# A change to a kernel

A Trainium2 kernel in raw Bass. Each change is traced through the code before it is run; then its result is given, and at the end why.

## The inputs

The reference program's inputs, by name, type and shape:

~~~text
dense_ctx: float32 [1024, 16]
ids: int32 [1024, 32]
tbl_0: float32 [12500, 16]
tbl_1: float32 [1250, 16]
tbl_2: float32 [12500, 16]
tbl_3: float32 [125000, 16]
tbl_4: float32 [12500, 16]
tbl_5: float32 [1250, 16]
tbl_6: float32 [1250, 16]
tbl_7: float32 [1000, 16]
tbl_8: float32 [1000, 16]
tbl_9: float32 [1250, 16]
tbl_10: float32 [12500, 16]
tbl_11: float32 [12500, 16]
tbl_12: float32 [125000, 16]
tbl_13: float32 [125000, 16]
tbl_14: float32 [1250, 16]
tbl_15: float32 [12500, 16]
tbl_16: float32 [12500, 16]
tbl_17: float32 [125000, 16]
tbl_18: float32 [1250, 16]
tbl_19: float32 [1000, 16]
tbl_20: float32 [1000, 16]
tbl_21: float32 [125000, 16]
tbl_22: float32 [125000, 16]
tbl_23: float32 [125000, 16]
tbl_24: float32 [125000, 16]
tbl_25: float32 [1000, 16]
tbl_26: float32 [12500, 16]
tbl_27: float32 [125000, 16]
tbl_28: float32 [12500, 16]
tbl_29: float32 [1250, 16]
tbl_30: float32 [125000, 16]
tbl_31: float32 [1000, 16]
W_top1: float32 [208, 512]
b_top1: float32 [512]
W_top2: float32 [512, 256]
b_top2: float32 [256]
W_top3: float32 [256, 1]
L0_rec_W0: float32 [32, 32, 64]
L0_rec_W1: float32 [32, 64, 64]
L0_rec_W2: float32 [32, 64, 64]
~~~

## The kernel

This version passes the check below.

~~~python
from contextlib import ExitStack
from itertools import islice
import concourse.bass as bass
from concourse import mybir
F32 = mybir.dt.float32
I32 = mybir.dt.int32
ALU = mybir.AluOpType
ACT = mybir.ActivationFunctionType
AX_X = mybir.AxisListType.X
P = 128
BATCH = 1024
FIELDS = 32
DIM = 16
MAPS = 64
DENSE = 16
HID1, HID2 = 512, 256
ROWS = [12500, 1250, 12500, 125000, 12500, 1250, 1250, 1000, 1000, 1250, 12500, 12500, 125000, 125000, 1250,
        12500, 12500, 125000, 1250, 1000, 1000, 125000, 125000, 125000, 125000, 1000, 12500, 125000, 12500,
        1250, 125000, 1000]
COLS = BATCH * DIM
HALF = 512
PAIR = 2 * HALF
ROWS_OF = [32, 32] + [64] * 15
STEPS = len(ROWS_OF)
FIRST_ROW = [sum(ROWS_OF[:s]) for s in range(STEPS + 1)]
QUART = P // FIELDS
GATHERS_OF = [n // QUART for n in ROWS_OF]
GATHERS = max(GATHERS_OF)
TILES = FIELDS * MAPS // P
SHIFT = [13, 14, 15, 16] + list(range(1, 13))
LOW = 4
GROUP = 2
BLOCK = 2 * PAIR
X0_ROWS = FIELDS + max(SHIFT)
RING_COLUMNS = 24 * PAIR
RING = 4
POOL_RING = 4
POOL_OF = {0: (0, 0), 1: (0, 0), 2: (2, 3), STEPS - 2: (5, 4), STEPS - 1: (5, 4)}
POOL_COUNT = [POOL_OF.get(s, (3, 3)) for s in range(STEPS)]
POOL_BEFORE = {0: [], 2: [3, 5], 3: [2, 3, 5], 4: [2, 3, 4, 5], 5: [2, 3, 4, 5, 5]}
GATHERED_FIRST = 54
GATHERS_AFTER = {1: [1, 1, 8], 2: [1, 1, 4]}
MORE_GATHERS = {(2, 1): [1, 9]}
AHEAD = {0: (12, 16)}
def width(s):
    return DIM * ROWS_OF[s]
def half(s):
    return width(s) // 2
def pool_tiles(s, l):
    return list(range(TILES - POOL_COUNT[s][l - 1], TILES)) if l else []
def groups_of(s, l):
    tiles = list(range(TILES - POOL_COUNT[s][l - 1])) if l else list(range(LOW))
    return [tiles[i:i + GROUP] for i in range(0, len(tiles), GROUP)]
STAGES = [(0, 0)] + [x for s in range(STEPS) for x in ((s, 1), (s + 1, 0), (s, 2)) if x[0] < STEPS]
NUMBER = {x: n for n, x in enumerate(STAGES)}
def before(x):
    return sum(len(groups_of(*y)) for y in STAGES[:NUMBER[x]])
def after(x):
    return before(x) + len(groups_of(*x))
def pool_before(x):
    return sum(len(pool_tiles(*y)) for y in STAGES[:NUMBER[x]])
def pool_after(x):
    return pool_before(x) + len(pool_tiles(*x))
LAST = STEPS - 1
CHUNKS = [(0, 5), (5, 9), (9, 13), (13, 16), (16, 17)]
FINAL = len(CHUNKS) - 1
FIRST_A, FIRST_B, SECOND_A, SECOND_B, THIRD = range(5)
PIECES = {}
for c, (_, end) in enumerate(CHUNKS[:FINAL]):
    for piece in (FIRST_A, FIRST_B, SECOND_A, SECOND_B, THIRD):
        PIECES.setdefault(end + min(piece, CHUNKS[c + 1][1] - end - 1), []).append((c, piece))
CHUNK_ROWS = [FIRST_ROW[end] - FIRST_ROW[a] for a, end in CHUNKS]
CHUNK_B = max(CHUNK_ROWS)
def runs(c):
    a, end = CHUNKS[c]
    cuts = [a] + [s for s in range(a + 1, end) if ROWS_OF[s] != ROWS_OF[s - 1]] + [end]
    return list(zip(cuts, cuts[1:]))
def inputs_after(c):
    return sum(2 * 3 * len(runs(i)) for i in range(c + 1)) - (2 if c == FINAL else 0)
H1_TILES, H2_TILES = HID1 // P, HID2 // P
SIGNALS_OF_CHUNK = 5
PIECES_OF_CHUNK = H1_TILES + H2_TILES + 1
def taken_before(s):
    return sum(2 if piece in (FIRST_A, FIRST_B) else 1 for i in range(s) for _, piece in PIECES.get(i, []))
def summed2_after(s):
    return FIRST_ROW[min(s + 1, LAST)] // 2 + (1 if s == LAST else 0)
def copies_after(s, l):
    return 4 * sum(1 for i in range(s + 1) if pool_tiles(i, l + 1))
def first_column(s, j):
    return TILES * DIM * FIRST_ROW[s] + width(s) * j
def tile_columns(s, j, count=1):
    at = first_column(s, j) % RING_COLUMNS
    return slice(at, at + width(s) * count)
def moved(s):
    return BLOCK // width(s)
def landed(s, j):
    return 16 * sum(1 for i in range(s % 2, s + 1, 2) if TILES // moved(i) > j // moved(s))
def last_in_place(s, j):
    a = first_column(s, j) - RING_COLUMNS
    found = [(i, t) for i in range(s + 1) for t in range(TILES)
             if a < first_column(i, t) + width(i) and first_column(i, t) < a + BLOCK]
    by_pool = [x for x in found if x[1] in pool_tiles(x[0], 2)]
    by_vector = [x for x in found if x not in by_pool]
    return by_vector[-1:], by_pool[-1:]
def rows_at(s):
    return X0_ROWS * DIM * FIRST_ROW[s]
def cin_tower_kernel(nc, table, ids, id_offset, dense_t, w0_a, w0_b, w0_sq, w1, w2,
                     wt1_a, wt1_b, bt1, wt2, bt2, wt3, x0_rows, out):
    with ExitStack() as ctx:
        def sb(name, shape, dt=F32):
            return ctx.enter_context(nc.sbuf_tensor(name, shape, dt))
        def psum(name, shape):
            return ctx.enter_context(nc.psum_tensor(name, shape, F32))
        def sem(name):
            return ctx.enter_context(nc.semaphore(name))
        ids_sb = sb("ids_sb", [P, BATCH // QUART], I32)
        off_sb = sb("off_sb", [P, 1], I32)
        row_sb = sb("row_sb", [P, BATCH // QUART], I32)
        emb = sb("emb", [P, 2, GATHERS * DIM])
        w0s_sb = sb("w0s_sb", [P, LOW, MAPS])
        wsq_sb = sb("wsq_sb", [P, MAPS])
        w1_sb = sb("w1_sb", [P, TILES, MAPS])
        w2_sb = sb("w2_sb", [P, TILES, MAPS])
        x0g = sb("x0g", [P, PAIR])
        x0bc = sb("x0bc", [P, RING_COLUMNS])
        prod = sb("prod", [P, RING, GROUP, PAIR])
        squares = sb("squares", [P, PAIR])
        pool_prod = sb("pool_prod", [P, POOL_RING, PAIR])
        x1_sb = sb("x1_sb", [P, PAIR])
        x2_sb = sb("x2_sb", [P, PAIR])
        relu = sb("relu", [P, 3, HALF])
        z = sb("z", [P, 3, BATCH // 2])
        zt_a = sb("zt_a", [P, CHUNK_B])
        zt_b = sb("zt_b", [MAPS + DENSE, BATCH])
        wt1a_sb = sb("wt1a_sb", [P, HID1])
        wt1b_sb = sb("wt1b_sb", [MAPS + DENSE, HID1])
        wt2_sb = sb("wt2_sb", [P, H1_TILES, HID2])
        h1 = sb("h1", [P, H1_TILES, CHUNK_B])
        h2 = sb("h2", [P, H2_TILES, CHUNK_B])
        y_sb = sb("y_sb", [1, CHUNK_B])
        wt3_sb = sb("wt3_sb", [P, HID2 // P])
        bt1_sb = sb("bt1_sb", [P, HID1 // P])
        bt2_sb = sb("bt2_sb", [P, HID2 // P])
        w0a_in = pool_prod[:, 0, 0:LOW * MAPS].rearrange("p (t k) -> p t k", k=MAPS)
        w0b_in = pool_prod[:, 1, 0:LOW * MAPS].rearrange("p (t k) -> p t k", k=MAPS)
        wsq_in = pool_prod[:, 2, 0:MAPS]
        y_ps = [psum(f"y{i}_ps", [P, HALF]) for i in range(2)]
        x1_ps = psum("x1_ps", [P, 2, HALF])
        x2_ps = psum("x2_ps", [P, 2, HALF])
        x0g_ps = psum("x0g_ps", [P, 2, HALF])
        final_ps = [x0g_ps[:, 0, :], x0g_ps[:, 1, :], x1_ps[:, 0, :], x1_ps[:, 1, :]]
        ids_in = sem("ids_in")
        weights_in = sem("weights_in")
        mlp_in = sem("mlp_in")
        rows_done = sem("rows_done")
        gathered = [sem(f"gathered{i}") for i in range(2)]
        scratch_out = [sem(f"scratch_out{i}") for i in range(2)]
        x0g_in = sem("x0g_in")
        bc_in = [[sem(f"bc_in{i}_{g}") for g in range(TILES // GROUP)] for i in range(2)]
        w0_ready = sem("w0_ready")
        x0g_placed = sem("x0g_placed")
        squared = sem("squared")
        squares_used = sem("squares_used")
        products = sem("products")
        products_used = sem("products_used")
        pool_products = sem("pool_products")
        pool_products_used = sem("pool_products_used")
        spread_done = [sem(f"spread{l}_done") for l in range(2)]
        copied = [sem(f"copied{l}") for l in range(2)]
        relu_done = [sem(f"relu{l}_done") for l in range(3)]
        summed = [sem(f"summed{l}") for l in range(3)]
        zt_ready = sem("zt_ready")
        zt_last = sem("zt_last")
        mlp_mm = sem("mlp_mm")
        mlp_act = sem("mlp_act")
        stored = sem("stored")
        def y_bank(x):
            return y_ps[NUMBER[x] % 2]
        block = ctx.enter_context(nc.Block())
        @block.sync
        def _(sp):
            def store_rows(s):
                turn, c = s % 2, DIM * GATHERS_OF[s]
                sp.wait_ge(gathered[turn], 16 * sum(GATHERS_OF[turn:s + 1:2]))
                for a, b in ((0, FIELDS), (FIELDS, X0_ROWS)):
                    rows = bass.AP(x0_rows.tensor, rows_at(s) + a * width(s), [[c, QUART * (b - a)], [1, c]])
                    sp.dma_start(rows, emb[0:QUART * (b - a), turn, 0:c]).then_inc(scratch_out[turn], 16)
            def load_x0g(s):
                sp.wait_ge(scratch_out[s % 2], 32 * (s // 2 + 1))
                if s > 0:
                    sp.wait_ge(x0g_placed, s)
                    sp.wait_ge(squared, s)
                rows = bass.AP(x0_rows.tensor, rows_at(s),
                               [[width(s), FIELDS], [QUART * width(s), QUART], [1, width(s)]])
                sp.dma_start(x0g[:, 0:width(s)], rows).then_inc(x0g_in, 16)
            def wait_free(s, j):
                by_vector, by_pool = last_in_place(s, j)
                for i, t in by_vector:
                    sp.wait_ge(products, before((i, 2)) + t // GROUP + 1)
                for i, t in by_pool:
                    sp.wait_ge(pool_products, pool_before((i, 2)) + pool_tiles(i, 2).index(t) + 1)
            def load_tiles(s):
                store_at, load_at = AHEAD.get(s, (TILES, TILES))
                for j in range(0, TILES + 1, moved(s)):
                    if s + 1 < STEPS:
                        if j == store_at:
                            store_rows(s + 1)
                        if j == load_at:
                            load_x0g(s + 1)
                    if j == TILES:
                        break
                    wait_free(s, j)
                    rows = bass.AP(x0_rows.tensor, rows_at(s) + SHIFT[j] * width(s),
                                   [[width(s), FIELDS], [0, QUART], [1, BLOCK]])
                    sp.dma_start(x0bc[:, tile_columns(s, j, moved(s))], rows
                                 ).then_inc(bc_in[s % 2][j // moved(s)], 16)
            sp.dma_start(ids_sb[:], ids).then_inc(ids_in, 16)
            sp.dma_start(off_sb[:], id_offset).then_inc(ids_in, 16)
            for dst, src in ((w0a_in, w0_a), (w0b_in, w0_b), (wsq_in, w0_sq), (w1_sb[:], w1), (w2_sb[:], w2)):
                sp.dma_start(dst, src).then_inc(weights_in, 16)
            store_rows(0)
            load_x0g(0)
            for s in range(STEPS):
                load_tiles(s)
                for dst, src in {2: ((wt1a_sb[:], wt1_a),),
                                 3: ((wt1b_sb[:], wt1_b), (wt3_sb[:], wt3), (bt1_sb[:], bt1), (bt2_sb[:], bt2)),
                                 4: ((wt2_sb[:], wt2), (zt_b[MAPS:, :], dense_t))}.get(s, ()):
                    sp.dma_start(dst, src).then_inc(mlp_in, 16)
            sp.wait_ge(stored, 16 * len(CHUNKS))
        @block.gpsimd
        def _(pool):
            all_gathers = iter([(s, n) for s in range(STEPS) for n in range(GATHERS_OF[s])])
            def gather(count):
                for s, n in islice(all_gathers, count):
                    turn, at = s % 2, FIRST_ROW[s] // QUART + n
                    if n == 0 and s >= 2:
                        pool.wait_ge(scratch_out[turn], 32 * (s // 2))
                    pool.indirect_dma_start(emb[:, turn, DIM * n:DIM * (n + 1)], None, table,
                                            bass.IndirectOffsetOnAxis(row_sb[:, at:at + 1], 0)
                                            ).then_inc(gathered[turn], 16)
            def layer(s, l, x):
                if not pool_tiles(s, l):
                    return
                gathers = MORE_GATHERS.get((s, l), GATHERS_AFTER[l])
                pool.wait_ge(copied[l - 1], copies_after(s, l - 1))
                for k, j in enumerate(pool_tiles(s, l)):
                    pool.wait_ge(bc_in[s % 2][j // moved(s)], landed(s, j))
                    n = pool_before((s, l)) + k
                    if n >= POOL_RING:
                        pool.wait_ge(pool_products_used, n - POOL_RING + 1)
                    pool.tensor_tensor(pool_prod[:, n % POOL_RING, 0:width(s)], x0bc[:, tile_columns(s, j)],
                                       x[:, 0:width(s)], ALU.mult).then_inc(pool_products, 1)
                    if k < len(gathers):
                        gather(gathers[k])
            pool.wait_ge(ids_in, 32)
            for cols in (slice(0, GATHERS_OF[0]), slice(GATHERS_OF[0], BATCH // QUART)):
                pool.tensor_tensor(row_sb[:, cols], ids_sb[:, cols],
                                   off_sb[:].to_broadcast([P, cols.stop - cols.start]), ALU.add).then_inc(rows_done, 1)
            pool.wait_ge(rows_done, 1)
            gather(GATHERS_OF[0])
            pool.wait_ge(rows_done, 2)
            gather(GATHERED_FIRST - GATHERS_OF[0])
            pool.wait_ge(w0_ready, 2)
            for s in range(STEPS):
                layer(s, 1, x1_sb)
                layer(s, 2, x2_sb)
        @block.vector
        def _(dve):
            def product(s, n, group, x, h=None):
                if n >= RING and h != 1:
                    dve.wait_ge(products_used, n - RING + 1)
                count = len(group)
                halves = slice(0, 2) if h is None else slice(h, h + 1)
                tiles = x0bc[:, tile_columns(s, group[0], count)].rearrange("p (t c) -> p t c", t=count)
                out, left = (t.rearrange("p t (h c) -> p t h c", h=2)[:, :, halves, :]
                             for t in (prod[:, n % RING, 0:count, 0:width(s)], tiles))
                right = x[:, halves, 0:half(s)].unsqueeze(1).to_broadcast(list(left.shape))
                made = dve.tensor_tensor(out, left, right, ALU.mult)
                if h != 0:
                    made.then_inc(products, 1)
            def layer0(s):
                dve.wait_ge(x0g_placed, s + 1)
                for g, group in enumerate(groups_of(s, 0)):
                    dve.wait_ge(bc_in[s % 2][group[0] // moved(s)], landed(s, group[0]))
                    product(s, before((s, 0)) + g, group, x0g_ps)
            def layer(s, l, x):
                for g, group in enumerate(groups_of(s, l)):
                    if l == 1:
                        dve.wait_ge(bc_in[s % 2][group[0] // moved(s)], landed(s, group[0]))
                    n = before((s, l)) + g
                    if g == 0:
                        for h in range(2):
                            dve.wait_ge(spread_done[l - 1], 4 * s + 2 * h + 2)
                            product(s, n, group, x, h)
                    else:
                        product(s, n, group, x)
            def sums(s, l):
                if l == 2:
                    dve.wait_ge(relu_done[2], summed2_after(LAST))
                else:
                    dve.wait_ge(relu_done[l], s + 1)
                dve.tensor_reduce(z[:, l, FIRST_ROW[s] // 2:FIRST_ROW[s + 1] // 2],
                                  relu[:, l, 0:half(s)].rearrange("p (b d) -> p b d", d=DIM), AX_X,
                                  ALU.add).then_inc(summed[l], 1)
            def last_input():
                dve.wait_ge(summed[2], 1)
                for h in range(2):
                    rows = ROWS_OF[LAST] // 2
                    at = FIRST_ROW[LAST] + rows * h
                    dve.tensor_copy(zt_b[0:MAPS, at:at + rows],
                                    z[MAPS * h:MAPS * (h + 1), 2, FIRST_ROW[LAST] // 2:]).then_inc(zt_last, 1)
            dve.wait_ge(weights_in, 16 * 5)
            dve.tensor_tensor(w0s_sb[:], w0a_in, w0b_in, ALU.add).then_inc(w0_ready, 1)
            dve.tensor_scalar(wsq_sb[:], wsq_in, 1.0 / QUART, None, ALU.mult).then_inc(w0_ready, 1)
            layer0(0)
            for s in range(STEPS):
                layer(s, 1, x1_ps)
                if s < LAST:
                    layer0(s + 1)
                sums(s, 0)
                layer(s, 2, x2_ps)
                sums(s, 1)
            sums(LAST, 2)
            last_input()
        @block.scalar
        def _(act):
            def place_x0g(s):
                act.wait_ge(x0g_in, 16 * (s + 1))
                if s > 0:
                    act.wait_ge(products, after((s - 1, 0)))
                taken = taken_before(s - 1)
                if taken > 0:
                    act.wait_ge(mlp_act, taken)
                act.activation(x0g_ps[:, :, 0:half(s)], x0g[:, 0:width(s)].rearrange("p (h c) -> p h c", h=2),
                               ACT.Copy).then_inc(x0g_placed, 1)
            def square(s):
                if s > 0:
                    act.wait_ge(squares_used, s)
                act.activation(squares[:, 0:width(s)], x0g[:, 0:width(s)], ACT.Square).then_inc(squared, 1)
            def finish(s, l, x=None, x_sb=None):
                ps = y_bank((s, l))
                act.wait_ge(products_used, after((s, l)))
                if x is not None:
                    for h in range(2):
                        for copy in range(2):
                            act.activation(x[MAPS * copy:MAPS * (copy + 1), h, 0:half(s)],
                                           ps[MAPS * h:MAPS * (h + 1), 0:half(s)], ACT.Relu
                                           ).then_inc(spread_done[l], 1)
                if l == 2 and s < LAST:
                    for b in range(ROWS_OF[s] // 2):
                        cols, at = slice(DIM * b, DIM * (b + 1)), FIRST_ROW[s] // 2 + b
                        act.activation(relu[:, l, cols], ps[:, cols], ACT.Relu,
                                       accum_out=z[:, l, at:at + 1]).then_inc(relu_done[l], 1)
                    return
                if s > 0 and l < 2:
                    act.wait_ge(summed[l], s)
                act.activation(relu[:, l, 0:half(s)], ps[:, 0:half(s)], ACT.Relu).then_inc(relu_done[l], 1)
                if x is not None and pool_tiles(s, l + 1):
                    act.wait_ge(relu_done[l], s + 1)
                    for h in range(2):
                        for copy in range(2):
                            act.activation(x_sb[MAPS * copy:MAPS * (copy + 1), half(s) * h:half(s) * (h + 1)],
                                           relu[MAPS * h:MAPS * (h + 1), l, 0:half(s)], ACT.Copy
                                           ).then_inc(copied[l], 1)
            def mlp_input(c, layers):
                first = FIRST_ROW[CHUNKS[c][0]]
                for l in layers:
                    if l == 2:
                        act.wait_ge(relu_done[2], summed2_after(CHUNKS[c][1] - 1))
                    else:
                        act.wait_ge(summed[l], CHUNKS[c][1])
                    for a, end in runs(c):
                        rows = slice(FIRST_ROW[a], FIRST_ROW[end])
                        dst = zt_b[0:MAPS, rows] if l == 2 else (
                            zt_a[MAPS * l:MAPS * (l + 1), rows.start - first:rows.stop - first])
                        dst = dst.rearrange("p (s h b) -> p s h b", s=end - a, h=2)
                        for h in range(2):
                            src = z[MAPS * h:MAPS * (h + 1), l, rows.start // 2:rows.stop // 2]
                            act.activation(dst[:, :, h, :], src.rearrange("p (s b) -> p s b", s=end - a),
                                           ACT.Copy).then_inc(zt_ready, 1)
            def hidden1(c, j, signal, ps):
                act.wait_ge(mlp_mm, SIGNALS_OF_CHUNK * c + signal)
                act.activation(h1[:, j, 0:CHUNK_ROWS[c]], ps, ACT.Relu, bias=bt1_sb[:, j:j + 1]).then_inc(mlp_act, 1)
            def hidden2(c, j, signal, ps):
                act.wait_ge(mlp_mm, SIGNALS_OF_CHUNK * c + signal)
                act.activation(h2[:, j, 0:CHUNK_ROWS[c]], ps, ACT.Relu, bias=bt2_sb[:, j:j + 1]).then_inc(mlp_act, 1)
            def output(c, signal, ps):
                n, first = CHUNK_ROWS[c], FIRST_ROW[CHUNKS[c][0]]
                act.wait_ge(mlp_mm, SIGNALS_OF_CHUNK * c + signal)
                if c > 0:
                    act.wait_ge(stored, 16 * c)
                act.activation(y_sb[:, 0:n], ps, ACT.Copy).then_inc(mlp_act, 1)
                act.wait_ge(mlp_act, PIECES_OF_CHUNK * (c + 1))
                act.dma_start(out[first:first + n, :].rearrange("b o -> o b"), y_sb[:, 0:n]).then_inc(stored, 16)
            def take(c, piece):
                n = CHUNK_ROWS[c]
                if piece in (FIRST_A, FIRST_B):
                    for j in range(2):
                        hidden1(c, 2 * piece + j, piece + 1, x0g_ps[:, piece, CHUNK_B * j:CHUNK_B * j + n])
                elif piece in (SECOND_A, SECOND_B):
                    j = piece - SECOND_A
                    hidden2(c, j, piece + 1, x0g_ps[:, j, 0:n])
                else:
                    output(c, piece + 1, x0g_ps[0:1, 1, 0:n])
            def last_chunk():
                n = CHUNK_ROWS[FINAL]
                for j in range(H1_TILES):
                    hidden1(FINAL, j, j + 1, final_ps[j][:, 0:n])
                for j in range(H2_TILES):
                    hidden2(FINAL, j, H1_TILES + j + 1, final_ps[j][:, 0:n])
                output(FINAL, H1_TILES + H2_TILES + 1, final_ps[2][0:1, 0:n])
            place_x0g(0)
            square(0)
            finish(0, 0, x1_ps, x1_sb)
            for s in range(STEPS):
                for c, piece in PIECES.get(s, []):
                    if piece == FIRST_A:
                        mlp_input(c, range(3))
                if s < LAST:
                    place_x0g(s + 1)
                    square(s + 1)
                finish(s, 1, x2_ps, x2_sb)
                if s < LAST:
                    finish(s + 1, 0, x1_ps, x1_sb)
                for c, piece in PIECES.get(s, []):
                    take(c, piece)
                if s == LAST:
                    mlp_input(FINAL, range(2))
                finish(s, 2)
            last_chunk()
        @block.tensor
        def _(pe):
            def contract(s, ps, w, moving, first, final):
                for h in range(2):
                    made = pe.matmul(ps[MAPS * h:MAPS * (h + 1), 0:half(s)], w,
                                     moving[:, half(s) * h:half(s) * (h + 1)], start=first, stop=final)
                return made
            def wait_bank(x):
                n = NUMBER[x]
                if n >= 2:
                    s, l = STAGES[n - 2]
                    pe.wait_ge(relu_done[l], summed2_after(s) if l == 2 else s + 1)
            def keep_going(x, count):
                for _ in range(count):
                    pe.matmul(y_bank(x)[0:MAPS, :], w1_sb[:, 0, :], w2_sb[:, 0:HALF // MAPS, :], start=True, stop=True)
            def layer0(s):
                wait_bank((s, 0))
                ps = y_bank((s, 0))
                pe.wait_ge(squared, s + 1)
                contract(s, ps, wsq_sb[:], squares[:], True, False).then_inc(squares_used, 1)
                groups = groups_of(s, 0)
                for g, group in enumerate(groups):
                    n = before((s, 0)) + g
                    pe.wait_ge(products, n + 1)
                    for i, t in enumerate(group):
                        made = contract(s, ps, w0s_sb[:, t, :], prod[:, n % RING, i, :], False, t == LOW - 1)
                    made.then_inc(products_used, 1)
            def layer(s, l, w, between={}):
                wait_bank((s, l))
                ps = y_bank((s, l))
                groups, tiles = groups_of(s, l), pool_tiles(s, l)
                for g, group in enumerate(groups):
                    for c, piece in between.get(g, []):
                        mlp(c, piece)
                    for k, t in enumerate(tiles):
                        if POOL_BEFORE[len(tiles)][k] == g:
                            n = pool_before((s, l)) + k
                            pe.wait_ge(pool_products, n + 1)
                            contract(s, ps, w[:, t, :], pool_prod[:, n % POOL_RING, :], False,
                                     False).then_inc(pool_products_used, 1)
                    n = before((s, l)) + g
                    pe.wait_ge(products, n + 1)
                    last = g == len(groups) - 1
                    for i, t in enumerate(group):
                        made = contract(s, ps, w[:, t, :], prod[:, n % RING, i, :], g == i == 0,
                                        last and i == len(group) - 1)
                    made.then_inc(products_used, 1)
            def mlp(c, piece):
                n, first = CHUNK_ROWS[c], FIRST_ROW[CHUNKS[c][0]]
                if piece in (FIRST_A, FIRST_B):
                    if piece == FIRST_A:
                        pe.wait_ge(zt_ready, inputs_after(c))
                        if c > 0:
                            pe.wait_ge(mlp_act, PIECES_OF_CHUNK * c)
                    for j in range(2):
                        ps = x0g_ps[:, piece, CHUNK_B * j:CHUNK_B * j + n]
                        out_f = slice(P * (2 * piece + j), P * (2 * piece + j + 1))
                        pe.matmul(ps, wt1a_sb[:, out_f], zt_a[:, 0:n], start=True, stop=False)
                        made = pe.matmul(ps, wt1b_sb[:, out_f], zt_b[:, first:first + n], start=False, stop=True)
                elif piece in (SECOND_A, SECOND_B):
                    j = piece - SECOND_A
                    pe.wait_ge(mlp_act, PIECES_OF_CHUNK * c + H1_TILES)
                    for k in range(H1_TILES):
                        made = pe.matmul(x0g_ps[:, j, 0:n], wt2_sb[:, k, P * j:P * (j + 1)],
                                         h1[:, k, 0:n], start=k == 0, stop=k == H1_TILES - 1)
                else:
                    pe.wait_ge(mlp_act, PIECES_OF_CHUNK * c + H1_TILES + H2_TILES)
                    for k in range(H2_TILES):
                        made = pe.matmul(x0g_ps[0:1, 1, 0:n], wt3_sb[:, k:k + 1], h2[:, k, 0:n], start=k == 0,
                                         stop=k == H2_TILES - 1)
                made.then_inc(mlp_mm, 1)
            def last_chunk():
                n, b = ROWS_OF[LAST], slice(FIRST_ROW[LAST], BATCH)
                pe.wait_ge(zt_ready, inputs_after(FINAL))
                pe.wait_ge(mlp_act, PIECES_OF_CHUNK * FINAL)
                for j in range(H1_TILES):
                    pe.matmul(final_ps[j][:, 0:n], wt1a_sb[:, P * j:P * (j + 1)], zt_a[:, 0:n], start=True, stop=False)
                pe.wait_ge(zt_last, 2)
                for j in range(H1_TILES):
                    pe.matmul(final_ps[j][:, 0:n], wt1b_sb[:, P * j:P * (j + 1)], zt_b[:, b], start=False,
                              stop=True).then_inc(mlp_mm, 1)
                pe.wait_ge(mlp_act, PIECES_OF_CHUNK * FINAL + H1_TILES)
                for j in range(H2_TILES):
                    for k in range(H1_TILES):
                        made = pe.matmul(final_ps[j][:, 0:n], wt2_sb[:, k, P * j:P * (j + 1)], h1[:, k, 0:n],
                                         start=k == 0, stop=k == H1_TILES - 1)
                    made.then_inc(mlp_mm, 1)
                pe.wait_ge(mlp_act, PIECES_OF_CHUNK * FINAL + H1_TILES + H2_TILES)
                for k in range(H2_TILES):
                    made = pe.matmul(final_ps[2][0:1, 0:n], wt3_sb[:, k:k + 1], h2[:, k, 0:n], start=k == 0,
                                     stop=k == H2_TILES - 1)
                made.then_inc(mlp_mm, 1)
            pe.wait_ge(weights_in, 16 * 5)
            pe.wait_ge(w0_ready, 2)
            pe.wait_ge(scratch_out[0], 32)
            keep_going((0, 0), 5)
            layer0(0)
            keep_going((0, 1), 2)
            for s in range(STEPS):
                layer(s, 1, w1_sb)
                if s < LAST:
                    layer0(s + 1)
                between = {}
                for c, piece in PIECES.get(s, []):
                    if c == piece == 0:
                        pe.wait_ge(mlp_in, 16 * 7)
                    if piece == THIRD:
                        between.setdefault(4, []).append((c, piece))
                    elif piece in (SECOND_A, SECOND_B) and (c, FIRST_B) in PIECES[s]:
                        between.setdefault(2, []).append((c, piece))
                    else:
                        mlp(c, piece)
                layer(s, 2, w2_sb, between)
            last_chunk()
def kernel(**inputs):
    import numpy as np
    import concourse.bacc as bacc
    from concourse.bass_utils import run_bass_kernel_spmd
    get = {k: np.asarray(v) for k, v in inputs.items()}
    w0 = get["L0_rec_W0"]
    p = np.arange(P)[:, None]
    left = (p // QUART + np.array(SHIFT)[None, :]) % FIELDS
    maps = np.broadcast_to(p % MAPS, left.shape)
    right = np.broadcast_to((p // QUART + QUART * (p % QUART)) % FIELDS, left.shape)
    low, other = left[:, :LOW], right[:, :LOW]
    twice = (low - other) % FIELDS == FIELDS // 2
    offsets = np.concatenate([[0], np.cumsum(ROWS)[:-1]]).astype(np.int32)
    arrays = {
        "table": np.concatenate([get[f"tbl_{f}"] for f in range(FIELDS)], axis=0),
        "ids": np.concatenate([get["ids"].T[:, FIRST_ROW[s]:FIRST_ROW[s + 1]].reshape(P, -1) for s in range(STEPS)],
                              axis=1),
        "id_offset": np.repeat(offsets, QUART)[:, None],
        "dense_t": get["dense_ctx"].T,
        "w0_a": w0[low, other],
        "w0_b": np.where(twice[:, :, None], np.zeros_like(w0[0, 0]), w0[other, low]),
        "w0_sq": w0[right[:, 0], right[:, 0]],
        "w1": get["L0_rec_W1"][left, maps],
        "w2": get["L0_rec_W2"][left, maps],
        "wt1_a": get["W_top1"][0:P],
        "wt1_b": get["W_top1"][P:],
        "bt1": get["b_top1"].reshape(HID1 // P, P).T,
        "wt2": get["W_top2"].reshape(HID1 // P, P, HID2).transpose(1, 0, 2),
        "bt2": get["b_top2"].reshape(HID2 // P, P).T,
        "wt3": get["W_top3"].reshape(HID2 // P, P).T,
    }
    arrays = {k: np.ascontiguousarray(a) for k, a in arrays.items()}
    nc = bacc.Bacc("TRN2", target_bir_lowering=False, num_devices=1)
    args = [nc.dram_tensor(k, a.shape, mybir.dt.from_np(a.dtype), kind="ExternalInput").ap()
            for k, a in arrays.items()]
    x0_rows = nc.dram_tensor("x0_rows", [X0_ROWS * COLS], F32, kind="Internal").ap()
    out = nc.dram_tensor("out", [BATCH, 1], F32, kind="ExternalOutput").ap()
    cin_tower_kernel(nc, *args, x0_rows, out)
    r = run_bass_kernel_spmd(nc, [arrays], core_ids=[0])
    return r.results[0]["out"]
~~~

## The check

Each version is built for the chip and then run in the instruction-level simulator with its race detector on. The run must end, and the outputs must be finite and agree with the reference within bounds. A version can fail by a data race, a semaphore race, a deadlock, NaN or inf, wrong values, a read of memory that it has not written, or a refusal by the build. The simulator fills memory that was never written with NaN and refuses most reads of bytes that still belong to an earlier tile.

## Change 1, to the kernel above

~~~diff
--- before.py
+++ after.py
@@ -82,10 +82,8 @@
 PIECES_OF_CHUNK = H1_TILES + H2_TILES + 1
 def taken_before(s):
     return sum(2 if piece in (FIRST_A, FIRST_B) else 1 for i in range(s) for _, piece in PIECES.get(i, []))
-def summed2_after(s):
-    return FIRST_ROW[min(s + 1, LAST)] // 2 + (1 if s == LAST else 0)
 def copies_after(s, l):
-    return 4 * sum(1 for i in range(s + 1) if pool_tiles(i, l + 1))
+    return sum(1 for i in range(s + 1) if pool_tiles(i, l + 1))
 def first_column(s, j):
     return TILES * DIM * FIRST_ROW[s] + width(s) * j
 def tile_columns(s, j, count=1):
@@ -129,6 +127,7 @@
         x1_sb = sb("x1_sb", [P, PAIR])
         x2_sb = sb("x2_sb", [P, PAIR])
         relu = sb("relu", [P, 3, HALF])
+        spare = sb("spare", [P, HALF])
         z = sb("z", [P, 3, BATCH // 2])
         zt_a = sb("zt_a", [P, CHUNK_B])
         zt_b = sb("zt_b", [MAPS + DENSE, BATCH])
@@ -169,6 +168,7 @@
         copied = [sem(f"copied{l}") for l in range(2)]
         relu_done = [sem(f"relu{l}_done") for l in range(3)]
         summed = [sem(f"summed{l}") for l in range(3)]
+        act_summed1 = sem("act_summed1")
         zt_ready = sem("zt_ready")
         zt_last = sem("zt_last")
         mlp_mm = sem("mlp_mm")
@@ -290,15 +290,12 @@
                     n = before((s, l)) + g
                     if g == 0:
                         for h in range(2):
-                            dve.wait_ge(spread_done[l - 1], 4 * s + 2 * h + 2)
+                            dve.wait_ge(spread_done[l - 1], 2 * s + h + 1)
                             product(s, n, group, x, h)
                     else:
                         product(s, n, group, x)
             def sums(s, l):
-                if l == 2:
-                    dve.wait_ge(relu_done[2], summed2_after(LAST))
-                else:
-                    dve.wait_ge(relu_done[l], s + 1)
+                dve.wait_ge(relu_done[l], s + 1)
                 dve.tensor_reduce(z[:, l, FIRST_ROW[s] // 2:FIRST_ROW[s + 1] // 2],
                                   relu[:, l, 0:half(s)].rearrange("p (b d) -> p b d", d=DIM), AX_X,
                                   ALU.add).then_inc(summed[l], 1)
@@ -319,7 +316,6 @@
                     layer0(s + 1)
                 sums(s, 0)
                 layer(s, 2, x2_ps)
-                sums(s, 1)
             sums(LAST, 2)
             last_input()
         @block.scalar
@@ -343,30 +339,39 @@
                 if x is not None:
                     for h in range(2):
                         for copy in range(2):
-                            act.activation(x[MAPS * copy:MAPS * (copy + 1), h, 0:half(s)],
-                                           ps[MAPS * h:MAPS * (h + 1), 0:half(s)], ACT.Relu
-                                           ).then_inc(spread_done[l], 1)
+                            made = act.activation(x[MAPS * copy:MAPS * (copy + 1), h, 0:half(s)],
+                                                  ps[MAPS * h:MAPS * (h + 1), 0:half(s)], ACT.Relu)
+                        made.then_inc(spread_done[l], 1)
                 if l == 2 and s < LAST:
                     for b in range(ROWS_OF[s] // 2):
                         cols, at = slice(DIM * b, DIM * (b + 1)), FIRST_ROW[s] // 2 + b
-                        act.activation(relu[:, l, cols], ps[:, cols], ACT.Relu,
-                                       accum_out=z[:, l, at:at + 1]).then_inc(relu_done[l], 1)
+                        made = act.activation(relu[:, l, cols], ps[:, cols], ACT.Relu, accum_out=z[:, l, at:at + 1])
+                    made.then_inc(relu_done[l], 1)
                     return
-                if s > 0 and l < 2:
+                if s > 0 and l == 0:
                     act.wait_ge(summed[l], s)
+                if s > 0 and l == 1:
+                    act.wait_ge(act_summed1, s)
                 act.activation(relu[:, l, 0:half(s)], ps[:, 0:half(s)], ACT.Relu).then_inc(relu_done[l], 1)
                 if x is not None and pool_tiles(s, l + 1):
                     act.wait_ge(relu_done[l], s + 1)
                     for h in range(2):
                         for copy in range(2):
-                            act.activation(x_sb[MAPS * copy:MAPS * (copy + 1), half(s) * h:half(s) * (h + 1)],
-                                           relu[MAPS * h:MAPS * (h + 1), l, 0:half(s)], ACT.Copy
-                                           ).then_inc(copied[l], 1)
+                            made = act.activation(x_sb[MAPS * copy:MAPS * (copy + 1), half(s) * h:half(s) * (h + 1)],
+                                                  relu[MAPS * h:MAPS * (h + 1), l, 0:half(s)], ACT.Copy)
+                    made.then_inc(copied[l], 1)
+            def sums1(s):
+                for b in range(ROWS_OF[s] // 2):
+                    cols, at = slice(DIM * b, DIM * (b + 1)), FIRST_ROW[s] // 2 + b
+                    made = act.activation(spare[:, cols], relu[:, 1, cols], ACT.Copy, accum_out=z[:, 1, at:at + 1])
+                made.then_inc(act_summed1, 1)
             def mlp_input(c, layers):
                 first = FIRST_ROW[CHUNKS[c][0]]
                 for l in layers:
                     if l == 2:
-                        act.wait_ge(relu_done[2], summed2_after(CHUNKS[c][1] - 1))
+                        act.wait_ge(relu_done[2], CHUNKS[c][1])
+                    elif l == 1:
+                        act.wait_ge(act_summed1, CHUNKS[c][1])
                     else:
                         act.wait_ge(summed[l], CHUNKS[c][1])
                     for a, end in runs(c):
@@ -424,6 +429,7 @@
                     finish(s + 1, 0, x1_ps, x1_sb)
                 for c, piece in PIECES.get(s, []):
                     take(c, piece)
+                sums1(s)
                 if s == LAST:
                     mlp_input(FINAL, range(2))
                 finish(s, 2)
@@ -439,7 +445,7 @@
                 n = NUMBER[x]
                 if n >= 2:
                     s, l = STAGES[n - 2]
-                    pe.wait_ge(relu_done[l], summed2_after(s) if l == 2 else s + 1)
+                    pe.wait_ge(relu_done[l], s + 1)
             def keep_going(x, count):
                 for _ in range(count):
                     pe.matmul(y_bank(x)[0:MAPS, :], w1_sb[:, 0, :], w2_sb[:, 0:HALF // MAPS, :], start=True, stop=True)
~~~

### Trace

1. The diff in order.
 - `summed2_after` goes; `copies_after` drops its factor 4 (`copied`).
 - New SBUF tensor `spare` [128, 512] fp32 and semaphore `act_summed1`.
 - DVE `layer`: the threshold on `spread_done` becomes `2 * s + h + 1`.
 - DVE `sums`: one threshold `s + 1`; `sums(s, 1)` leaves the loop, with its wait on `relu_done[1]`.
 - ACT `finish`: one increment per pair of spreads, per row loop at l = 2, and per four copies. The guard of `relu[:, 1]` moves to `act_summed1`.
 - ACT `sums1` is new: it reads `relu[:, 1]` and writes `spare` and `z[:, 1]`.
 - ACT `mlp_input`: new thresholds on `relu_done[2]` and `act_summed1`. The main loop calls `sums1(s)` after `take`.
 - PE `wait_bank`: threshold `s + 1` for every layer.

2. Space, in bytes per partition.
 - ids, off, row and emb take 1024 + 4 + 1024 + 2048 = 4100. The w0s, wsq, w1 and w2 tiles add 1024 + 256 + 8192, giving 13572.
 - x0g 4096, x0bc 98304, prod 32768, squares 4096 and pool_prod 16384 give 169220. x1_sb and x2_sb 8192, relu 6144 and z 6144 give 189700.
 - CHUNK_B is 256, so zt_a takes 1024; zt_b 4096, wt1a and wt1b 4096, wt2 4096, h1 4096, h2 2048 and y 1024 give 210180. The three small tensors add 32, giving 210212.
 - `spare` adds 2048: 212260. The Trainium skill's SBUF page gives about 208 KiB usable, 212992. It fits by several hundred bytes, which leaves room for padding the few tiny tensors.

3. Spread counts. ACT now increments `spread_done[l]` twice per step: after both copies of h = 0, then after both of h = 1. At s = 0 DVE waits 1 and 2; at s = 8, 17 and 18; at s = 16, 33 and 34. These equal the totals at those points. Can the first copy of a pair be unfinished when the second increments? The Trainium skill's TensorE page describes ACT as a strict FIFO, and the increment sits on the later activation itself. The kernel's DVE uses the same form: product h = 0 has no increment and h = 1 carries it. The count closes.

4. Copies. POOL_COUNT is (0, 0) at s = 0 and 1, (2, 3) at s = 2, (3, 3) in the middle and (5, 4) at 15 and 16. ACT increments `copied[0]` once per step from s = 2, so Pool at s = 2 waits 1 and at s = 16 waits 15. `copied[1]` runs the same way, and the totals match.

5. Layer 2 counts. `relu_done[2]` rises once per step: after the row loop for s < 16, after the single activation at s = 16. `mlp_input(0)` at s = 5 waits 5, and steps 0 to 4 have issued it. `sums(LAST, 2)` waits 17, the final total. Every row writes its own column of `z[:, 2]`. Is rewriting `relu[:, 2]` at s + 1 ordered? Stage (s+2, 0) has stage (s, 2) two places before it, so PE waits `relu_done[2] >= s + 1` before that stage's matmuls. ACT then waits for their `products_used` in `finish(s+2, 0)` ahead of `finish(s+1, 2)`. At the end, (15, 2) to (16, 2) goes through stages (16, 1) and (16, 2): NUMBER of (15, 2) is 48, of (16, 1) is 49 and of (16, 2) is 50. Stage 50 waits for stage 48, and ACT waits stage 50's products. Ordered.

6. `act_summed1` counts. `sums1(s)` brings it to s + 1. `finish(s, 1)` waits s before overwriting `relu[:, 1]`, which orders the earlier reads and also the next write of `spare`. `mlp_input(0)` waits 5 after `sums1(4)`, and the final one waits 17 after `sums1(16)`. No cycle appears. DVE no longer touches `z[:, 1]`, so the columns have a single writer, 16 per step at s = 0 and 32 at s = 2 and later. The operands are SBUF fp32, and `accum_out` is already used at l = 2, hence legal on ACT.

7. Does `sums1(s)` wait for its input? The writer is `act.activation(relu[:, l, 0:half(s)], ps[:, 0:half(s)], ACT.Relu).then_inc(relu_done[l], 1)` in `finish(s, 1)`, and the reader is `act.activation(spare[:, cols], relu[:, 1, cols], ACT.Copy, ...)` on the same engine. The removed DVE sum held `dve.wait_ge(relu_done[l], s + 1)`; `sums1` has no wait. For s = 2 to 16, `pool_tiles(s, 2)` is not empty, so `finish(s, 1)` itself runs `act.wait_ge(relu_done[l], s + 1)` before the copies, and the later reads inherit it.

8. At s = 0 and 1 `pool_tiles(s, 2)` is empty, so that branch with its wait is skipped. Does another wait carry the fact? At s = 0, ACT runs `finish(0, 1)`, then `finish(1, 0)`, then `sums1(0)`; PIECES has nothing there.
 - `finish(1, 0)` waits `products_used >= after((1, 0))`. PE's stage (1, 0) has number 2 and its `wait_bank` asks `relu_done[0] >= 1`, not `relu_done[1]`.
 - PE first waits on `relu_done[1] >= 1` at stage 3, (0, 2), after the increments ACT has taken.
 - DVE's products for stage (1, 0) rest on `x0g_placed >= 2`, issued before this relu. DVE's waits on `spread_done[1]` concern activations before it too.
 - The wait in `finish(1, 0)` under `s > 0 and l == 0` is `summed[0] >= 1`, a reduction of layer 0. The copy block there is skipped because `pool_tiles(1, 1)` is empty.
 
 So no semaphore path leads from the relu write to the 16 reads in `sums1(0)`. At s = 1, `finish(2, 0)` does enter the copy block, but waits `relu_done[0] >= 3`; PE's stage (2, 0), number 5, waits for (0, 2). Stage (1, 1)'s relu is again uncovered.

9. Does queue order suffice? The Trainium skill's VectorE page states that a same-engine read after write needs a semaphore, and measured stale reads for adjacent instructions, a ScalarE accumulator operand included; an intervening operation removed the measured effect on DVE. Five activations lie between here, so hardware may well give right numbers. The kernel nevertheless waits on its own `relu_done[l]` before its copies and on `summed[2]` before `last_input`, the treatment for such reads, and the detector judges ordering rather than elapsed time.

10. Weighing: counts, space, legality and liveness close. The remaining fault is the unordered ACT write and read of `relu[:, 1]` at steps 0 and 1, present on every run. The forecast is a data race first met in `sums1(0)`; the doubt is whether the detector accepts ACT's own order across intervening activations.

Verdict before the run: it fails with a data race (chance of passing: 22 in 100).

### Result

The version failed with a data race.

~~~text
RaceCondition: Single-core race (core 0)
READ(relu) without proper synchronization with prior op WRITE(relu) which is Activation instruction #14, but this READ is only synchronized with Activation instructions through #9.
Prior Instruction I-2420 : ACT Activation out=[dt.float32@relu_set+512:[[1536, 128], [1, 256]]] in=[dt.float32@y1_ps_set:[[512, 128], [1, 256]], 0, 1, 0] func=ActivationFunctionType.Relu  update:S[relu1_done]++1
Current Instruction I-2428 : ACT Activation out=[dt.float32@spare_set:[[512, 128], [1, 16]], dt.float32@z_set+512:[[1536, 128], [1, 1]]] in=[dt.float32@relu_set+512:[[1536, 128], [1, 16]], 0, 1, 0] func=ActivationFunctionType.Copy 
~~~

## Trying a fix

Steps 7 and 8 found this fault. I-2420, Activation #14, is the unobserved write of `relu[:, 1]` in `finish(0, 1)`; I-2428 is the first read in `sums1(0)`, synchronized only through #9. The wait in `sums1` must cover `relu_done[1]`, steps 0 and 1 included.

~~~diff
--- before.py
+++ after.py
@@ -362,4 +362,5 @@
                     made.then_inc(copied[l], 1)
             def sums1(s):
+                act.wait_ge(relu_done[1], s + 1)
                 for b in range(ROWS_OF[s] // 2):
                     cols, at = slice(DIM * b, DIM * (b + 1)), FIRST_ROW[s] // 2 + b
~~~

`finish(s, 1)` raises `relu_done[1]` once per step, so `s + 1` is its total before `sums1(s)`; the increment is on the write itself and already issued, so no deadlock arises. Steps 2 to 16 repeat a wait already met. No space or count changes. The remaining risk is a second race hidden so far, in the merged increments or the reuse of `spare`; step 6 orders the latter, and the merged counts rest on in-order completion. Chance of passing: 91 in 100.

The patched version passed the check.

The run confirms that one wait in `sums1` closes the race; nothing was run on a chip. The patch cures the fault. "steps 0 and 1 included" is false for step 1: there `finish(2, 0)` has waited on `relu_done[0] >= 3`, which a later activation than the relu of `finish(1, 1)` raises. Only step 0 lacked order, so the wait is redundant from step 1 on. Nothing of the change is given up.

## Why change 1 failed

The rule goes with what step 9 takes from the Trainium skill's VectorE page: when ACT reads what ACT itself wrote, the checker wants a semaphore wait that covers the write, or an explicit drain, before the read. Before the change DVE did the reading, and the wait on `relu_done[1]` in `sums(s, 1)` protected it. Harm on a chip is unclear: that page reports one intervening DVE operation removing the stale read, and here five activations intervene.

The trace in hindsight. The forecast of a data race first met in `sums1(0)` was right, and step 8 decided it with its account of step 0. Step 8 is false about step 1: the wait on `relu_done[0] >= 3` that it names does cover the relu of `finish(1, 1)`. The message counts ACT's proven activations as a prefix ("through #9"), and steps 3 to 5 rest on the same rule. Step 10 repeats the error where it names steps 0 and 1. The result settles step 10's doubt: the checker does not accept ACT's own order across intervening activations. The patched version also supports, in the simulator only, the merged increments of steps 3 to 5, and its build supports the conclusion of step 2 that `spare` fits.

To carry over. When a reduction moves from one engine to the engine that wrote its input, check that the wait on the write's semaphore moves with it or that another wait before the read covers the write, and test any wait inherited from a conditional block on the trips where that block is skipped.
